# A change to a kernel

A Trainium2 kernel in raw Bass. Each change is traced through the code before it is run; then its result is given, and at the end why.

## The inputs

From the reference program:

~~~python
kernel_name = 'mk_flamingo_gated_d2_seqx_r8_961d6b'
~~~

The reference program's inputs, by name, type and shape:

~~~text
x: float32 [16, 128, 128]
ctx_768: float32 [16, 128, 96]
mask_BxS2_bf1: bool [16, 128]
g_xattn: float32 [2]
g_ffn: float32 [2]
L0_xattn_Wv: float32 [64, 128]
L0_xattn_bv: float32 [64]
L0_xattn_Wt: float32 [64, 96]
L0_xattn_bt: float32 [64]
L0_ffn_w_gate: float32 [512, 128]
L0_ffn_w_up: float32 [512, 128]
L0_ffn_w_down: float32 [128, 512]
L1_xattn_g_norm: float32 [128]
L1_xattn_null_kv: float32 [2, 64]
L1_xattn_Wq: float32 [128, 1024]
L1_xattn_Wkv: float32 [96, 2048]
L1_xattn_Wout: float32 [1024, 128]
L1_xattn_g_out: float32 [128]
L1_ffn_clip_x: float32 [1]
L1_ffn_clip_down: float32 [1]
L1_ffn_w_gate: float32 [352, 128]
L1_ffn_w_up: float32 [352, 128]
L1_ffn_w_down: float32 [128, 352]
~~~

## The kernel

This version passes the check below. Parts that the changes do not touch are left out, as marked.

~~~python
from contextlib import ExitStack
import concourse.bass as bass
from concourse import mybir
ALU = mybir.AluOpType
ACT = mybir.ActivationFunctionType
AX_X = mybir.AxisListType.X
AX_XY = mybir.AxisListType.XY
F32 = mybir.dt.float32
F32R = mybir.dt.float32r
BF16 = mybir.dt.bfloat16
U8 = mybir.dt.uint8
MAGIC = 12582912.0
LN_EPS = 1e-5
COS_EPS = 1e-8
SCALE_FLOOR = 1e-5
QMAX = 127.0
class Signal:
    def __init__(self, sem, per=0, start=0):
        self.sem, self.per, self.start = sem, per, start
    def at(self, k, turn=0):
        return turn * self.per + (k + self.start)
def flamingo_kernel(nc, x, ctx_in, mask, g_xattn, g_ffn, wv0, bv0, wt0, bt0, wg0, wu0, wd0, g_norm, null_kv,
                    wq, wkv, wout, g_out, clip_x, clip_down, wg1, wu1, wd1, out):
    B, S, D = x.shape
    CD = ctx_in.shape[2]
    H0 = wv0.shape[0]
    I0 = wg0.shape[0]
    INNER = wq.shape[1]
    DH = null_kv.shape[1]
    NH = INNER // DH
    I1 = wg1.shape[0]
    P = 128
    assert S == P and D == P and 2 * DH == P
    G = 4
    NG = B // G
    T = G * S
    C0 = I0 // P
    NCH = INNER // P
    HPU = 4
    UPT = 2 * NH // HPU
    NPAIR = B // 2
# ... lines 42 to 48 stand in the diff
    with es:
# ... lines 50 to 56 left out
        bank = [psum[:, n, :] for n in range(8)]
        gu_bank = [(bank[5], bank[6]), (bank[4], bank[2])]
        X = sb("X", [P, B, D])
        KT = sb("KT", [P, NCH, B * S])
        V = sb("V", [P, B, NH, VW])
        xT = sb("xT", [P, B * S])
        null_logit = sb("null_logit", [P, B, NH])
        ident = sb("ident", [P, P])
        ones = sb("ones", [P, P])
        half = sb("half", [P, 16])
        wvT0 = sb("wvT0", [P, H0])
        wtT0 = sb("wtT0", [CD, H0])
        nq = sb("nq", [P, NH])
        nw = sb("nw", [NH, D])
        wgT1 = sb("wgT1", [P, I1], BF16)
        wuT1 = sb("wuT1", [P, I1], BF16)
        wdT1 = sb("wdT1", [P, NC1, D], BF16)
        gout_bc = sb("gout_bc", [P, D])
        swd_bc = sb("swd_bc", [P, D])
        bcol = sb("bcol", [H0, 2])
        gn_col = sb("gn_col", [P, 1])
        tg = sb("tg", [P, 6])
        mcol = sb("mcol", [P, B])
        not_mcol = sb("not_mcol", [P, B])
        ms0 = sb("ms0", [P, 8])
        rs1 = sb("rs1", [P, 2, 8])
# ... lines 83 to 92 left out
        wkv_hi, wkv_lo = split.carve(2 * INNER, 0), split.carve(2 * INNER)
# ... lines 94 to 97 left out
        wgT0 = work.carve(I0 // 2, 0, BF16)
        wuT0 = work.carve(I0 // 2, None, BF16)
        wdT0 = work.carve(I0 // 2, None, BF16).rearrange("p (c d) -> p c d", c=C0)
# ... lines 101 to 118 left out
        wq_f = work.carve(INNER, 7700)
        Sx = [work.carve(HPU * (S + 1), n * HPU * (S + 1)).rearrange("p (h k) -> p h k", h=HPU) for n in range(4)]
        PTs = [work.carve(HPU * S) for _ in range(2)]
        on = [work.carve(HPU * DH) for _ in range(2)]
        oTs = [work.carve(2 * S) for _ in range(2)]
        pnT = work.carve(2 * S)[0:NH, :]
        yS = work.carve(2 * D).rearrange("p (b d) -> p b d", b=2)
        assert work.at <= FREE_EARLY
        qT = work.carve(NCH * 2 * S, FREE_EARLY).rearrange("p (c t) -> p c t", c=NCH)
# ... lines 128 to 153 stand in the diff
        Hh = KT[:, 1:1 + NC1, :]
        ud = work.carve(T, 0).rearrange("p (b d) -> p b d", b=G)
        xq1 = work.carve(T // 2, None, BF16)
        sg1 = [work.carve(T) for _ in range(2)]
# ... lines 158 to 191 left out
        hgm = sb("hgm", [P, NG * NC1])
        g1 = sb("g1", [P, 2])
        gx = sb("gx", [1, 2])
        sx = sb("sx", [P, 4])
# ... lines 196 to 205 stand in the diff
        cm_done = sig("cm_done", 1)
# ... lines 207 to 298 left out
        def bcast(col, n):
            k = col.shape[1]
            return col.rearrange("p (k o) -> p k o", o=1).to_broadcast([P, k, n])
# ... lines 302 to 327 left out
        def _(sp):
            def load(dst, src, signal_):
# ... lines 330 to 354 stand in the diff
                sp.dma_start(ctx_g, ctx_v[:, bass.ds(i * G, G), :]).then_inc(ctx_loaded.sem, 16)
# ... lines 356 to 359 left out
            def keys(turn, hg):
                slot = 2 * (hg % 2)
                sp.dma_start(kTs[:, slot:slot + 2, :],
                             KT[:, 2 * hg:2 * hg + 2, bass.ds(turn * (2 * S), 2 * S)]).then_inc(k_copied[hg].sem, 16)
# ... lines 364 to 379 left out
        def _(pool):
# ... lines 381 to 383 left out
            pool.memset(ident[:, :], 0.0).then_inc(consts.sem, 1)
            pool.memset(ones[:, :], 1.0).then_inc(consts.sem, 1)
            pool.memset(half[:, :], -0.5).then_inc(consts.sem, 1)
            pool.memset(nvb, 0.0).then_inc(consts.sem, 1)
# ... lines 388 to 391 left out
            for k in range(2):
                if k > 0:
                    pool.wait_ge(setup_p.sem, setup_p.at(k))
# ... lines 395 to 414 stand in the diff
                pool.tensor_copy(xs_hi, src).then_inc(xs_hi_ready.sem, 1)
                pool.wait_ge(xs_hi_ready.sem, xs_hi_ready.at(1 if turn is None else 2, 0 if turn is None else turn))
                settle(pool)
                pool.tensor_tensor(xs_lo, src, xs_hi.bitcast(F32), ALU.subtract).then_inc(xs_ready.sem, 1)
# ... lines 419 to 424 stand in the diff
                    pool.tensor_copy(cm_g[:, :, CD:CD + 1].rearrange("p b o -> p (b o)"),
# ... lines 426 to 431 stand in the diff
                if s is None:
                    pool.wait_ge(kv_done.sem, kv_done.at(0, NG))
                    split_x(None, 0)
                if f is not None:
                    pool.wait_ge(hscale.sem, hscale.at(4, f))
                    settle(pool)
                    for b in range(G):
                        pool.tensor_scalar(hbuf[:, b, :], hbuf[:, b, :], hs[:, b:b + 1], MAGIC, ALU.mult,
                                           ALU.add).then_inc(uh_ready.sem, 1)
# ... lines 441 to 479 left out
            with pool.Fori(0, NG // 2) as i:
                for p in range(2):
# ... lines 482 to 484 left out
                    pool.tensor_tensor(xp, xp, yo[p], ALU.add).then_inc(e_out.sem, 1)
        @block.scalar
        def _(act):
# ... lines 488 to 491 left out
            def load(dst, src):
# ... lines 493 to 531 stand in the diff
                if j < NCH:
                    act.activation(KT[:, j, bass.ds(i * T, T)], src, ACT.Copy).then_inc(kv_out.sem, 1)
                else:
                    b, hf = (j - NCH) // 2, (j - NCH) % 2
# ... lines 536 to 544 stand in the diff
                               ACT.Copy).then_inc(q_out.sem, 1)
            def silu(f, b):
# ... lines 547 to 549 left out
                act.activation(hbuf[:, b, :], gu_bank[b % 2][0], ACT.Silu, scale=dqg[:, b:b + 1]).then_inc(silu_done.sem, 1)
            def h_quantised(f, b):
# ... lines 552 to 556 left out
                act.activation(hqT[b % 2].rearrange("p c t -> p (c t)"), bank[5 + b % 2], ACT.Identity,
                               bias=-MAGIC).then_inc(hqT_ready.sem, 1)
            def a_step(s, f):
                att, ffn = s is not None, f is not None
# ... lines 561 to 563 left out
                if not att:
                    act.wait_ge(kv_done.sem, kv_done.at(0, NG))
                    act.activation(wq_hi, wq_f, ACT.Copy).then_inc(wq_split.sem, 1)
                if att:
                    act.wait_ge(ctx_tr.sem, ctx_tr.at(1, s))
                    act.activation(ctxT[0:CD, :], bank[0][0:CD, :], ACT.Copy).then_inc(ctxT_ready.sem, 1)
                    act.wait_ge(ctx_tr.sem, ctx_tr.at(2, s))
# ... lines 571 to 580 stand in the diff
                    act.activation(sq[0:H0, :], t_sb[0:H0, :], ACT.Square).then_inc(sqt_ready.sem, 1)
                    act.wait_ge(vT_done.sem, vT_done.at(1, s))
                    act.activation(v_sb[0:H0, :], bank[3][0:H0, :], ACT.Identity,
# ... lines 584 to 589 stand in the diff
                    act.wait_ge(norm2_done.sem, norm2_done.at(1, s))
# ... lines 591 to 596 stand in the diff
                else:
                    q_evac(1, 0, 0, bank[0])
                    q_evac(2, 0, 1, bank[1])
                if ffn:
# ... lines 601 to 607 left out
                if ffn:
# ... lines 609 to 614 stand in the diff
                    for j in range(7, 12):
                        kv_evac(s, j)
                if ffn:
                    act.wait_ge(xtr3_done.sem, xtr3_done.at(1, f))
                    act.activation(xT[:, bass.ds(f * T, T)], bank[3], ACT.Identity,
                                   scale=gn_col[:, 0:1]).then_inc(xT_ready.sem, 1)
                if att:
                    kv_evac(s, 12)
                    act.wait_ge(xtr_done.sem, xtr_done.at(2, s))
                    act.activation(xqT, bank[3], ACT.Identity, bias=-MAGIC).then_inc(xqT_ready.sem, 1)
                    kv_evac(s, 13)
                if ffn:
                    act.wait_ge(nT_done.sem, nT_done.at(1, f))
                    act.activation(nT[0:NH, :], bank[2][0:NH, :], ACT.Copy).then_inc(nT_ready.sem, 1)
# ... lines 629 to 631 left out
                if ffn:
# ... lines 633 to 638 stand in the diff
                    m = (k - 3) % UPT
# ... lines 640 to 642 left out
                    act.activation(oTs[m % 2], bank[6][:, 0:2 * S], ACT.Copy).then_inc(ot_out.sem, 1)
                if k == 3 and not first:
                    act.wait_ge(pnt_done.sem, pnt_done.at(0, turn))
                    act.activation(pnT, bank[6][0:NH, 0:2 * S], ACT.Copy).then_inc(pnt_out.sem, 1)
# ... lines 647 to 663 left out
            def d_step(s, f):
                if f is not None:
                    act.activation(table_out[:, :], sx[:, 0:1], ACT.Silu)
                    for c, (a, m) in enumerate(CHUNKS1):
# ... lines 668 to 670 left out
                        act.activation(sg1[c % 2][0:m, :], bank[1 + 2 * c][0:m, :], ACT.Silu,
                                       scale=dq1[0:m, 0, c:c + 1]).then_inc(d_silu.sem, 1)
# ... lines 673 to 687 left out
        def _(pe):
# ... lines 689 to 692 left out
            def transpose(dst, src):
                m = src.shape[0]
                return pe.transpose(dst, src, ident[0:m, 0:m])
            def product3(dst, a_hi, a_lo, b_hi, b_lo):
                pe.matmul(dst, a_hi, b_hi, start=True, stop=False)
# ... lines 698 to 733 stand in the diff
                if j < NCH:
                    w = slice(j * P, (j + 1) * P)
                    ins = product3(dst, wkv_hi[0:CD + 1, w], wkv_lo[0:CD + 1, w], ca_hi[0:CD + 1, :], ca_lo[0:CD + 1, :])
# ... lines 737 to 760 left out
            def gate_up(f, b):
# ... lines 762 to 772 left out
                pe.matmul(up, xqT[:, b * S:(b + 1) * S], wuT0, start=True, stop=True).then_inc(gu_done.sem, 1)
# ... lines 774 to 780 left out
            def a_step(s, f):
                att, ffn = s is not None, f is not None
                if ffn:
                    gate_up(f, 0)
# ... lines 785 to 790 stand in the diff
                    pe.wait_ge(kv_out.sem, kv_out.at(0, s))
                    for b in range(G):
                        ins = transpose(bank[1][0:CD + 1, b * S:(b + 1) * S], cm_g[:, b, :])
# ... lines 794 to 796 left out
                if att:
# ... lines 798 to 803 left out
                    pe.matmul(bank[0][0:H0, :], wtT0[:, :], ctxT[0:CD, :], start=True, stop=True).then_inc(tT_done.sem, 1)
                    pe.wait_ge(xnT_ready.sem, xnT_ready.at(1, s))
# ... lines 806 to 813 stand in the diff
                    gate_up(f, 3)
# ... lines 815 to 820 stand in the diff
                        pe.wait_ge(h_ready.sem, h_ready.at(4, f))
                    for b in range(G):
                        tk = slice(b * S, (b + 1) * S)
                        ins = pe.matmul(bank[2][:, tk], v_sb[0:H0, tk], t_sb[0:H0, tk], start=True, stop=True)
# ... lines 825 to 848 left out
                if ffn:
                    pe.wait_ge(silu_done.sem, silu_done.at(G, f))
                    down(f, 0)
# ... lines 852 to 862 stand in the diff
                    kv(s, 8)
                if ffn:
# ... lines 865 to 884 left out
                if ffn:
# ... lines 886 to 888 left out
                    pe.matmul(bank[2][0:NH, :], nq[:, :], xT[:, bass.ds(f * T, T)], start=True, stop=True).then_inc(nT_done.sem, 1)
# ... lines 890 to 892 left out
                if ffn:
                    pe.wait_ge(nT_ready.sem, nT_ready.at(1, f))
                    settle(pe)
# ... lines 896 to 901 stand in the diff
                if not tail:
# ... lines 903 to 906 left out
                    for j in range(HPU):
                        rows = slice(DH * (j % 2), DH * (j % 2) + DH)
# ... lines 909 to 1013 left out
        def _(dve):
# ... lines 1015 to 1019 left out
# ... lines 1020 to 1080 stand in the diff
                settle(dve)
                for b in range(G):
                    dve.bn_stats(st_[:, b, :], row(g, b)).then_inc(signal_.sem, 1)
# ... lines 1084 to 1100 left out
            def a_step(s, f):
                att, ffn = s is not None, f is not None
                cw = cosw.rearrange("p b d -> p (b d)")
# ... lines 1104 to 1115 stand in the diff
                if ffn:
                    h_product(f, 1)
                    h_max(f, 0)
                if att:
                    dve.wait_ge(ca_hi_ready.sem, ca_hi_ready.at(1, s))
                    dve.tensor_tensor(ca_lo[0:CD + 1, :], bank[1][0:CD + 1, :], ca_hi[0:CD + 1, :].bitcast(F32),
# ... lines 1122 to 1135 stand in the diff
                    dve.tensor_tensor(hc[:, :], hm[:, :], dqu[:, :], ALU.mult).then_inc(hscale.sem, 1)
                    dve.wait_ge(hscale.sem, hscale.at(1, f))
                    dve.tensor_scalar(hc[:, :], hc[:, :], SCALE_FLOOR, 1.0 / QMAX, ALU.max, ALU.mult).then_inc(hscale.sem, 1)
                    dve.wait_ge(hscale.sem, hscale.at(2, f))
                    dve.reciprocal(hr[:, :], hc[:, :]).then_inc(hscale.sem, 1)
# ... lines 1141 to 1168 left out
                if att:
                    dve.wait_ge(rstd_done.sem, rstd_done.at(2, s))
# ... lines 1171 to 1176 stand in the diff
                if att:
                    dve.wait_ge(quant_step.sem, quant_step.at(1, s))
                    dve.tensor_scalar(dq[:, :], am[:, :], SCALE_FLOOR, 1.0 / QMAX, ALU.max, ALU.mult).then_inc(quant_step.sem, 1)
                    dve.wait_ge(quant_step.sem, quant_step.at(2, s))
                    dve.reciprocal(qi[:, :], dq[:, :]).then_inc(quant_step.sem, 1)
                    dve.tensor_scalar(dqg[:, :], dq[:, :], ms0[:, 3:4], None, ALU.mult)
                    dve.tensor_scalar(dqu[:, :], dq[:, :], ms0[:, 4:5], None, ALU.mult).then_inc(quant_step.sem, 1)
                    dve.wait_ge(quant_step.sem, quant_step.at(4, s))
# ... lines 1185 to 1190 stand in the diff
                now, before = not tail, has(2, k, first, tail)
                sim = psum[:, 2 * (k % 2):2 * (k % 2) + 2, 0:2 * S].rearrange("p a (c t) -> p c a t", c=2)
                m = (k - 2) % UPT
                o = bank[5][:, 0:HPU * VW].rearrange("p (h e) -> p h e", h=HPU)
                if now:
                    dve.wait_ge(sim_done.sem, sim_done.at(k + 1, turn))
                    dve.tensor_reduce(mx[:, :].rearrange("p (c a) -> p c a", a=2), sim, AX_X, ALU.max).then_inc(max_done.sem, 1)
# ... lines 1198 to 1279 left out
            def d_max(f, c):
                m = CHUNKS1[c][1]
                dve.wait_ge(d_h.sem, d_h.at(c + 1, f))
                return dve.tensor_reduce(hgm[0:m, bass.ds(f * NC1 + c, 1)], Hh[0:m, c, bass.ds(f * T, T)], AX_X, ALU.max,
                                         apply_absolute_value=True)
# ... lines 1285 to 1305 left out
            with dve.Fori(0, NG // 2) as i:
                for p in range(2):
                    dve.wait_ge(e_u.sem, e_u.at(p + 1, i))
                    for c0, c1, m in parts:
                        ins = dve.tensor_scalar(uh[p][0:m, c0:c1, :], uh[p][0:m, c0:c1, :], MAGIC + QMAX,
                                                MAGIC - QMAX - 1.0, ALU.min, ALU.max)
                    ins.then_inc(e_cl.sem, 1)
                    dve.wait_ge(e_cl.sem, e_cl.at(p + 1, i))
                    dve.wait_ge(e_down.sem, e_down.at(p - 1, i))
# ... lines 1315 to 1320 stand in the diff
                                      swd_bc[:, :].rearrange("p (o d) -> p o d", o=1).to_broadcast([P, G, D]),
# ... lines 1322 to 1326 left out
def kernel(**inputs):
# ... lines 1328 to 1332 left out
    for name in _INS:
# ... lines 1334 to 1337 left out
        args.append(nc.dram_tensor(f"in_{name}", a.shape, mybir.dt.from_np(a.dtype), kind="ExternalInput").ap())
    shape = inputs['x'].shape
    args.append(nc.dram_tensor("out_x", shape, F32, kind="ExternalOutput").ap())
# ... lines 1341 to 1343 left out
~~~

## The check

Each version is built for the chip and then run in the instruction-level simulator with its race detector on. The run must end, and the outputs must be finite and agree with the reference within bounds. A version can fail by a data race, a semaphore race, a deadlock, NaN or inf, wrong values, a read of memory that it has not written, or a refusal by the build. The simulator fills memory that was never written with NaN and refuses most reads of bytes that still belong to an earlier tile.

## Change 1, to the kernel above

~~~diff
--- before.py
+++ after.py
@@ -42,7 +42,8 @@
     VW = DH + 1
     CHUNKS1 = [(0, 128), (128, 128), (256, I1 - 256)]
     NC1 = len(CHUNKS1)
-    SMALL_LOADS = 11
+    SMALL_LOADS = 8
+    W1_LOADS = 5
     SETUP_V = 18
     ATT_SCALE = float(DH) ** -0.5
     es = ExitStack()
@@ -128,26 +129,33 @@
         kTs = work.carve(4 * 2 * S).rearrange("p (c t) -> p c t", c=4)
         assert work.at <= 7700
         wo = work.carve(NCH * D, 7700).rearrange("p (c d) -> p c d", c=NCH)
-        KTf = KT[:, :, :].rearrange("p c t -> p (c t)")
         kat = [0]
         def stage(cols):
-            a = KTf[:, kat[0]:kat[0] + cols]
+            room = B * S - T
+            assert cols <= room
+            if kat[0] % room + cols > room:
+                kat[0] += room - kat[0] % room
+            c, at = divmod(kat[0], room)
             kat[0] += cols
-            return a
-        wkv_f = stage(2 * INNER)
+            return KT[:, c, T + at:T + at + cols]
+        wkv_f = []
+        w0 = []
+        for _ in range(2):
+            wkv_f.append(stage(INNER))
+            w0.append(stage(I0))
+        wo_f = stage(NCH * D).rearrange("p (c d) -> p c d", c=NCH)
+        w0.append(stage(I0))
+        prod = stage(INNER)
         nk_bc = stage(DH)
-        prod = stage(INNER)
-        wo_f = stage(NCH * D).rearrange("p (c d) -> p c d", c=NCH)
         wL0 = stage(P)
         wT0 = stage(CD)
-        w0 = [stage(I0) for _ in range(3)]
+        nv_col = stage(1)
+        ex = stage(2)
+        gates = stage(6)
         w1 = [stage(NC1 * P) for _ in range(2)] + [stage(I1)]
+        go_f = stage(D)
         u1 = [stage(NC1 * P) for _ in range(2)] + [stage(I1)]
         nvb = stage(NCH * NH).rearrange("p (c h) -> p c h", c=NCH)
-        nv_col = stage(1)
-        go_f = stage(D)
-        ex = stage(2)
-        gates = stage(6)
         mask_f = stage(S)[0:B, :]
         mask_u8 = stage(S // 4)[0:B, :].bitcast(U8)
         XN = KT[:, 0, :].rearrange("p (b d) -> p b d", b=B)
@@ -196,10 +204,11 @@
         dq1 = sb("dq1", [P, 2, NC1])
         sig = signal
         waits_met = sig("waits_met")
-        ld_small, ld_l0, ld_w0, ld_x, ld_wq, ld_wkv, ld_w1, ld_wo = (sig("ld_" + n) for n in (
-            "small", "l0", "w0", "x", "wq", "wkv", "w1", "wo"))
+        ld_mask, ld_bias, ld_small, ld_l0, ld_w0, ld_x0, ld_x, ld_wq, ld_wkv, ld_w1, ld_wo = (
+            sig("ld_" + n) for n in ("mask", "bias", "small", "l0", "w0", "x0", "x", "wq", "wkv", "w1", "wo"))
         ctx_loaded = sig("ctx_loaded", 16, start=0)
         stored = sig("stored")
+        wkv_hi_done, wkv_lo_done = sig("wkv_hi_done"), sig("wkv_lo_done")
         consts = sig("consts")
         ident_ready = sig("ident_ready")
         setup_v, setup_a, setup_t, setup_p = (sig("setup_" + n) for n in ("vector", "scalar", "tensor", "pool"))
@@ -330,25 +339,27 @@
                 sp.dma_start(dst, src).then_inc(signal_.sem, 16)
             x_v = x.rearrange("b s d -> s b d")
             ctx_v = ctx_in.rearrange("b s d -> s b d")
-            load(X[:, 0:G, :], x_v[:, 0:G, :], ld_x)
+            load(X[:, 0:G, :], x_v[:, 0:G, :], ld_x0)
             load(wL0[0:H0, :], wv0, ld_l0)
             load(wT0[0:H0, :], wt0, ld_l0)
+            load(wkv_f[0][0:CD, :], wkv[:, 0:INNER], ld_wkv)
+            load(wkv_f[0][CD:CD + 1, :].rearrange("p (h e) -> p h e", h=NH),
+                 null_kv[0:1, :].rearrange("o (h e) -> o h e", h=1).to_broadcast([1, NH, DH]), ld_wkv)
             for n, w in enumerate((wg0, wu0)):
                 load(w0[n].rearrange("p (c d) -> p c d", c=C0), w.rearrange("(c p) d -> p c d", p=P), ld_w0)
             load(w0[2], wd0, ld_w0)
-            load(wkv_f[0:CD, :], wkv, ld_wkv)
-            load(wkv_f[CD:CD + 1, 0:INNER].rearrange("p (h e) -> p h e", h=NH),
-                 null_kv[0:1, :].rearrange("o (h e) -> o h e", h=1).to_broadcast([1, NH, DH]), ld_wkv)
+            load(wkv_f[1][0:CD, :], wkv[:, INNER:2 * INNER], ld_wkv)
             load(wq_f, wq, ld_wq)
             load(nk_bc, null_kv[0:1, :].to_broadcast([P, DH]), ld_wq)
-            load(X[:, G:B, :], x_v[:, G:B, :], ld_x)
             sp.wait_ge(setup_v.sem, setup_v.at(1))
             for n, w in enumerate((wg1, wu1)):
-                for c, (a, m) in enumerate(CHUNKS1):
-                    load(w1[n][0:m, c * P:(c + 1) * P], w[a:a + m, :], ld_w1)
+                load(w1[n][:, 0:2 * P].rearrange("p (c d) -> p c d", c=2), w[0:2 * P, :].rearrange("(c p) d -> p c d", p=P),
+                     ld_w1)
+                load(w1[n][0:I1 - 2 * P, 2 * P:3 * P], w[2 * P:I1, :], ld_w1)
             load(w1[2], wd1, ld_w1)
             wo_v = wout.rearrange("(c p) d -> p c d", p=P)
             load(wo_f, wo_v, ld_wo)
+            load(X[:, G:B, :], x_v[:, G:B, :], ld_x)
             with sp.Fori(1, NG) as i:
                 sp.wait_ge(ctx_tr.sem, ctx_tr.at(0, i))
                 settle(sp)
@@ -395,20 +406,21 @@
                 pool.affine_select(out=nvb[DH * k:DH * k + DH], in_=nvb[DH * k:DH * k + DH],
                                    compare_op=ALU.not_equal, fill=1.0, base=-k, pattern=[[-2, NCH], [1, NH]],
                                    channel_multiplier=0).then_inc(setup_p.sem, 1)
-            pool.wait_ge(ld_small.sem, ld_small.at(16 * SMALL_LOADS))
-            pool.wait_ge(setup_p.sem, setup_p.at(2))
-            pool.tensor_scalar(nvb, nvb, nv_col, None, ALU.mult).then_inc(setup_p.sem, 1)
-            pool.wait_ge(ld_wq.sem, ld_wq.at(32))
-            pool.tensor_tensor(prod.rearrange("p (h e) -> p h e", h=NH), wq_f.rearrange("p (h e) -> p h e", h=NH),
-                               nk_bc.rearrange("p (o e) -> p o e", o=1).to_broadcast([P, NH, DH]),
-                               ALU.mult).then_inc(setup_p.sem, 1)
-            pool.wait_ge(setup_v.sem, setup_v.at(3))
-            pool.tensor_copy(V[:, :, :, DH:VW].rearrange("p b h o -> p b (h o)"), bcast(mcol[:, :], NH)).then_inc(setup_p.sem, 1)
             def rsqrt(src, mid_buf, dst, scale, eps, n, mid, done, k_mid, turn):
                 settle(pool)
                 pool.tensor_scalar(mid_buf, src, scale, eps, ALU.mult, ALU.add).then_inc(mid.sem, 1)
                 pool.wait_ge(mid.sem, mid.at(k_mid, turn))
                 pool.tensor_tensor(dst, mid_buf, half[:, 0:n], ALU.pow).then_inc(done.sem, 1)
+            def prepare_weights():
+                pool.wait_ge(ld_small.sem, ld_small.at(16 * SMALL_LOADS))
+                pool.wait_ge(setup_p.sem, setup_p.at(2))
+                pool.tensor_scalar(nvb, nvb, nv_col, None, ALU.mult).then_inc(setup_p.sem, 1)
+                pool.wait_ge(ld_wq.sem, ld_wq.at(32))
+                pool.tensor_tensor(prod.rearrange("p (h e) -> p h e", h=NH), wq_f.rearrange("p (h e) -> p h e", h=NH),
+                                   nk_bc.rearrange("p (o e) -> p o e", o=1).to_broadcast([P, NH, DH]),
+                                   ALU.mult).then_inc(setup_p.sem, 1)
+                pool.wait_ge(setup_v.sem, setup_v.at(3))
+                pool.tensor_copy(V[:, :, :, DH:VW].rearrange("p b h o -> p b (h o)"), bcast(mcol[:, :], NH)).then_inc(setup_p.sem, 1)
             def split_x(turn, pair):
                 pool.wait_ge(q_done.sem, q_done.at(0 if turn is None else 4, 0 if turn is None else turn))
                 src = xT[:, bass.ds(pair * (2 * S), 2 * S)]
@@ -419,6 +431,9 @@
             def a_step(s, f):
                 if s is not None:
                     pool.wait_ge(ctx_loaded.sem, ctx_loaded.at(16, s))
+                    if f is None:
+                        pool.wait_ge(setup_v.sem, setup_v.at(3))
+                        pool.wait_ge(setup_p.sem, setup_p.at(2))
                     pool.wait_ge(ctx_tr.sem, ctx_tr.at(0, s))
                     settle(pool)
                     pool.tensor_tensor(cm_g[:, :, 0:CD], ctx_g, bcast(mcol[:, bass.ds(s * G, G)], CD), ALU.mult)
@@ -426,6 +441,8 @@
                                      not_mcol[:, bass.ds(s * G, G)]).then_inc(cm_done.sem, 1)
                     pool.wait_ge(stats.sem, stats.at(2 * G, s))
                     rsqrt(mv[:, :, 1], ve[:, :], rstd[:, :], 1.0, LN_EPS, G, ve_done, rstd_done, 1, s)
+                    if f is None:
+                        prepare_weights()
                     for k in range(2):
                         pool.wait_ge(norm2_out.sem, norm2_out.at(k + 1, s))
                         pool.tensor_tensor(rn[:, k, :], n2[:, k, :], half[:, 0:G], ALU.pow).then_inc(rnorm.sem, 1)
@@ -493,39 +510,43 @@
                 act.dma_start(dst, src).then_inc(ld_small.sem, 16)
             ctx_v = ctx_in.rearrange("b s d -> s b d")
             row = "(o n) -> o n"
-            load(mask_u8, mask)
             act.dma_start(ctx_g, ctx_v[:, 0:G, :]).then_inc(ctx_loaded.sem, 16)
+            act.dma_start(mask_u8, mask).then_inc(ld_mask.sem, 16)
+            act.dma_start(bcol[:, 0:1], bv0.rearrange("(n o) -> n o", o=1)).then_inc(ld_bias.sem, 16)
+            act.dma_start(bcol[:, 1:2], bt0.rearrange("(n o) -> n o", o=1)).then_inc(ld_bias.sem, 16)
             load(gates[:, 0:2], g_xattn.rearrange(row, o=1).to_broadcast([P, 2]))
             load(gates[:, 2:4], g_ffn.rearrange(row, o=1).to_broadcast([P, 2]))
             load(gates[:, 4:5], clip_x.rearrange(row, o=1).to_broadcast([P, 1]))
             load(gates[:, 5:6], clip_down.rearrange(row, o=1).to_broadcast([P, 1]))
-            load(bcol[:, 0:1], bv0.rearrange("(n o) -> n o", o=1))
-            load(bcol[:, 1:2], bt0.rearrange("(n o) -> n o", o=1))
             load(gn_col[:, :], g_norm.rearrange("(n o) -> n o", o=1))
-            load(go_f, g_out.rearrange(row, o=1).to_broadcast([P, D]))
             nv = null_kv[1:2, :].rearrange("o n -> n o")
             load(nv_col[0:DH, :], nv)
             load(nv_col[DH:P, :], nv)
-            act.wait_ge(ld_small.sem, ld_small.at(16 * SMALL_LOADS))
-            act.activation(tg[:, 0:4], gates[:, 0:4], ACT.Tanh).then_inc(setup_a.sem, 1)
-            act.activation(ex, gates[:, 4:6], ACT.Exp, scale=-1.0).then_inc(setup_a.sem, 1)
+            load(go_f, g_out.rearrange(row, o=1).to_broadcast([P, D]))
             act.wait_ge(setup_t.sem, setup_t.at(2))
-            act.activation(wvT0[:, :], bank[0][:, 0:H0], ACT.Copy)
-            act.activation(wtT0[:, :], bank[0][0:CD, H0:2 * H0], ACT.Copy).then_inc(setup_a.sem, 1)
-            act.wait_ge(ld_wkv.sem, ld_wkv.at(32))
-            act.activation(wkv_hi[0:CD + 1, 0:INNER], wkv_f[0:CD + 1, 0:INNER], ACT.Copy)
-            act.activation(wkv_hi[0:CD, INNER:2 * INNER], wkv_f[0:CD, INNER:2 * INNER], ACT.Copy).then_inc(setup_a.sem, 1)
-            for n, w in enumerate((wgT0, wuT0, wdT0)):
-                act.wait_ge(setup_t.sem, setup_t.at(4 + n))
-                dst = w if n < 2 else w.rearrange("p c d -> p (c d)")
-                act.activation(dst, bank[2 + n], ACT.Identity, bias=-MAGIC).then_inc(setup_a.sem, 1)
-            for n, w in enumerate((wgT1, wuT1)):
-                act.wait_ge(setup_t.sem, setup_t.at(7 + n))
-                act.activation(w[:, :], bank[5 + n][:, 0:I1], ACT.Identity, bias=-MAGIC).then_inc(setup_a.sem, 1)
-            act.wait_ge(setup_t.sem, setup_t.at(9))
-            for c, (a, m) in enumerate(CHUNKS1):
-                ins = act.activation(wdT1[0:m, c, :], bank[7][0:m, c * P:(c + 1) * P], ACT.Identity, bias=-MAGIC)
-            ins.then_inc(setup_a.sem, 1)
+            act.activation(wvT0[:, :], bank[3][:, 0:H0], ACT.Copy)
+            act.activation(wtT0[:, :], bank[3][0:CD, H0:2 * H0], ACT.Copy).then_inc(setup_a.sem, 1)
+            def split_wkv(n):
+                rows = CD + 1 - n
+                act.wait_ge(ld_wkv.sem, ld_wkv.at(16 * 3))
+                act.activation(wkv_hi[0:rows, n * INNER:(n + 1) * INNER], wkv_f[n][0:rows, :], ACT.Copy).then_inc(wkv_hi_done.sem, 1)
+            def gate_functions():
+                act.wait_ge(ld_small.sem, ld_small.at(16 * SMALL_LOADS))
+                act.activation(tg[:, 0:4], gates[:, 0:4], ACT.Tanh).then_inc(setup_a.sem, 1)
+                act.activation(ex, gates[:, 4:6], ACT.Exp, scale=-1.0).then_inc(setup_a.sem, 1)
+            def ternary_out():
+                for n, w in enumerate((wgT0, wuT0, wdT0)):
+                    act.wait_ge(setup_t.sem, setup_t.at(4 + n))
+                    dst = w if n < 2 else w.rearrange("p c d -> p (c d)")
+                    act.activation(dst, bank[4 + n], ACT.Identity, bias=-MAGIC).then_inc(setup_a.sem, 1)
+            def int8_out():
+                for n, w in enumerate((wgT1, wuT1)):
+                    act.wait_ge(setup_t.sem, setup_t.at(7 + n))
+                    act.activation(w[:, :], bank[4 + n][:, 0:I1], ACT.Identity, bias=-MAGIC).then_inc(setup_a.sem, 1)
+                act.wait_ge(setup_t.sem, setup_t.at(9))
+                for c, (a, m) in enumerate(CHUNKS1):
+                    ins = act.activation(wdT1[0:m, c, :], bank[6][0:m, c * P:(c + 1) * P], ACT.Identity, bias=-MAGIC)
+                ins.then_inc(setup_a.sem, 1)
             def kv_evac(i, j):
                 act.wait_ge(kv_done.sem, kv_done.at(j + 1, i))
                 src = bank[(1, 7)[j % 2]]
@@ -536,9 +557,6 @@
                     n = NH // 2
                     dst = V[:, bass.ds(i * G + b, 1), n * hf:n * hf + n, 0:DH].rearrange("p o h e -> p (o h) e")
                     act.activation(dst, src.rearrange("p (h e) -> p h e", h=n), ACT.Copy).then_inc(kv_out.sem, 1)
-            act.wait_ge(setup_v.sem, setup_v.at(SETUP_V))
-            act.wait_ge(setup_t.sem, setup_t.at(11))
-            act.wait_ge(setup_p.sem, setup_p.at(5))
             def q_evac(count, turn, hg, src):
                 act.wait_ge(q_done.sem, q_done.at(count, turn))
                 act.activation(qT[:, 2 * hg:2 * hg + 2, :], src.rearrange("p (c t) -> p c t", c=2),
@@ -571,10 +589,14 @@
                     act.activation(ca_hi[0:CD + 1, :], bank[1][0:CD + 1, :], ACT.Copy).then_inc(ca_hi_ready.sem, 1)
                 if ffn:
                     silu(f, 1)
+                else:
+                    split_wkv(0)
                 if att:
                     act.wait_ge(xtr_done.sem, xtr_done.at(1, s))
                     act.activation(xnT, bank[3], ACT.Copy).then_inc(xnT_ready.sem, 1)
                     act.wait_ge(tT_done.sem, tT_done.at(1, s))
+                    if not ffn:
+                        act.wait_ge(ld_bias.sem, ld_bias.at(32))
                     act.activation(t_sb[0:H0, :], bank[0][0:H0, :], ACT.Identity,
                                    bias=bcol[:, 1:2]).then_inc(t_ready.sem, 1)
                     act.wait_ge(t_ready.sem, t_ready.at(1, s))
@@ -584,6 +606,8 @@
                                    bias=bcol[:, 0:1]).then_inc(v_ready.sem, 1)
                 if ffn:
                     silu(f, 2)
+                else:
+                    split_wkv(1)
                 if att:
                     kv_evac(s, 0)
                     act.wait_ge(v_ready.sem, v_ready.at(1, s))
@@ -591,6 +615,9 @@
                     act.activation(sq[0:H0, :], v_sb[0:H0, :], ACT.Square).then_inc(sqv_ready.sem, 1)
                 if ffn:
                     silu(f, 3)
+                else:
+                    gate_functions()
+                    ternary_out()
                 if att:
                     for j in range(1, 5):
                         kv_evac(s, j)
@@ -609,6 +636,8 @@
                     h_quantised(f, 2)
                 if att:
                     kv_evac(s, 6)
+                    if not ffn:
+                        int8_out()
                 if ffn:
                     h_quantised(f, 3)
                 if att:
@@ -633,6 +662,10 @@
                     act.wait_ge(ntr_done.sem, ntr_done.at(1, f))
                     act.activation(null_logit[:, bass.ds(f * G, G), :].rearrange("p b h -> p (b h)"),
                                    bank[2][:, 0:G * NH], ACT.Copy).then_inc(null_ready.sem, 1)
+                else:
+                    act.wait_ge(setup_v.sem, setup_v.at(SETUP_V))
+                    act.wait_ge(setup_t.sem, setup_t.at(11))
+                    act.wait_ge(setup_p.sem, setup_p.at(5))
             run_a(act, a_step)
             def c_step(turn, k, first=False, last=False, tail=False):
                 if has(3, k, first, tail):
@@ -698,36 +731,41 @@
                 pe.matmul(dst, a_hi, b_lo, start=False, stop=False)
                 return pe.matmul(dst, a_lo, b_hi, start=False, stop=True)
             pe.wait_ge(ident_ready.sem, ident_ready.at(1))
+            pe.wait_ge(ld_l0.sem, ld_l0.at(32))
             pe.wait_ge(setup_v.sem, setup_v.at(2))
             transpose(bank[1][:, 0:B], mask_f).then_inc(setup_t.sem, 1)
-            pe.wait_ge(ld_l0.sem, ld_l0.at(32))
-            transpose(bank[0][:, 0:H0], wL0[0:H0, :])
-            transpose(bank[0][0:CD, H0:2 * H0], wT0[0:H0, :]).then_inc(setup_t.sem, 1)
-            pe.wait_ge(setup_v.sem, setup_v.at(4))
-            pe.matmul(bank[7][:, 0:3], ones[:, :], ms0[:, 0:3], start=True, stop=True).then_inc(setup_t.sem, 1)
-            pe.wait_ge(setup_v.sem, setup_v.at(8))
-            for n in range(3):
-                for c in range(C0):
-                    ins = transpose(bank[2 + n][:, c * P:(c + 1) * P], w0[n][:, c * P:(c + 1) * P])
+            transpose(bank[3][:, 0:H0], wL0[0:H0, :])
+            transpose(bank[3][0:CD, H0:2 * H0], wT0[0:H0, :]).then_inc(setup_t.sem, 1)
+            def weight_sums():
+                pe.wait_ge(setup_v.sem, setup_v.at(4))
+                pe.matmul(bank[4][:, 0:3], ones[:, :], ms0[:, 0:3], start=True, stop=True).then_inc(setup_t.sem, 1)
+            def ternary_transposes():
+                pe.wait_ge(setup_v.sem, setup_v.at(8))
+                for n in range(3):
+                    for c in range(C0):
+                        ins = transpose(bank[4 + n][:, c * P:(c + 1) * P], w0[n][:, c * P:(c + 1) * P])
+                    ins.then_inc(setup_t.sem, 1)
+            def int8_transposes():
+                pe.wait_ge(setup_v.sem, setup_v.at(16))
+                for n in range(2):
+                    pe.wait_ge(setup_a.sem, setup_a.at(4 + n))
+                    for c, (a, m) in enumerate(CHUNKS1):
+                        ins = transpose(bank[4 + n][:, a:a + m], u1[n][0:m, c * P:(c + 1) * P])
+                    ins.then_inc(setup_t.sem, 1)
+                pe.wait_ge(setup_a.sem, setup_a.at(6))
+                for c, (a, m) in enumerate(CHUNKS1):
+                    ins = transpose(bank[6][0:m, c * P:(c + 1) * P], u1[2][:, a:a + m])
                 ins.then_inc(setup_t.sem, 1)
-            pe.wait_ge(setup_v.sem, setup_v.at(16))
-            for n in range(2):
-                for c, (a, m) in enumerate(CHUNKS1):
-                    ins = transpose(bank[5 + n][:, a:a + m], u1[n][0:m, c * P:(c + 1) * P])
+            def null_values_out():
+                pe.wait_ge(setup_p.sem, setup_p.at(3))
+                pe.wait_ge(ld_wo.sem, ld_wo.at(16))
+                pe.wait_ge(setup_a.sem, setup_a.at(7))
+                for c in range(NCH):
+                    ins = pe.matmul(bank[4][0:NH, 0:D], nvb[:, c, :], wo_f[:, c, :], start=(c == 0), stop=(c == NCH - 1))
                 ins.then_inc(setup_t.sem, 1)
-            for c, (a, m) in enumerate(CHUNKS1):
-                ins = transpose(bank[7][0:m, c * P:(c + 1) * P], u1[2][:, a:a + m])
-            ins.then_inc(setup_t.sem, 1)
-            pe.wait_ge(setup_p.sem, setup_p.at(3))
-            pe.wait_ge(ld_wo.sem, ld_wo.at(16))
-            pe.wait_ge(setup_a.sem, setup_a.at(3))
-            for c in range(NCH):
-                ins = pe.matmul(bank[0][0:NH, 0:D], nvb[:, c, :], wo_f[:, c, :], start=(c == 0), stop=(c == NCH - 1))
-            ins.then_inc(setup_t.sem, 1)
-            pe.matmul(bank[1][:, 0:D], rs1[:, 0, 6:7].to_broadcast([P, P]), ident[:, :], start=True,
-                      stop=True).then_inc(setup_t.sem, 1)
-            pe.wait_ge(setup_v.sem, setup_v.at(SETUP_V))
-            pe.wait_ge(setup_a.sem, setup_a.at(10))
+                pe.wait_ge(setup_a.sem, setup_a.at(8))
+                pe.matmul(bank[5][:, 0:D], rs1[:, 0, 6:7].to_broadcast([P, P]), ident[:, :], start=True,
+                          stop=True).then_inc(setup_t.sem, 1)
             def kv(i, j):
                 pe.wait_ge(kv_out.sem, kv_out.at(max(j - 1, 0), i))
                 dst = bank[(1, 7)[j % 2]]
@@ -785,6 +823,9 @@
                 if att:
                     pe.wait_ge(cm_done.sem, cm_done.at(1, s))
                     pe.wait_ge(cos_step.sem, cos_step.at(0, s))
+                    if not ffn:
+                        pe.wait_ge(setup_v.sem, setup_v.at(3))
+                        pe.wait_ge(setup_a.sem, setup_a.at(1))
                     for b in range(G):
                         ins = transpose(bank[0][0:CD, b * S:(b + 1) * S], ctx_g[:, b, :])
                     ins.then_inc(ctx_tr.sem, 1)
@@ -806,8 +847,12 @@
                     pe.matmul(bank[3][0:H0, :], wvT0[:, :], xnT, start=True, stop=True).then_inc(vT_done.sem, 1)
                 if ffn:
                     gate_up(f, 2)
+                else:
+                    weight_sums()
                 if att:
                     pe.wait_ge(ca_lo_ready.sem, ca_lo_ready.at(1, s))
+                    if not ffn:
+                        pe.wait_ge(wkv_lo_done.sem, wkv_lo_done.at(1))
                     kv(s, 0)
                     norms(s, 0, sqt_ready)
                 if ffn:
@@ -815,6 +860,8 @@
                 if att:
                     kv(s, 1)
                     norms(s, 1, sqv_ready)
+                    if not ffn:
+                        ternary_transposes()
                     kv(s, 2)
                     pe.wait_ge(v_ready.sem, v_ready.at(1, s))
                     if ffn:
@@ -852,11 +899,16 @@
                     h_transposes(f, 2)
                 if att:
                     kv(s, 6)
+                    if not ffn:
+                        int8_transposes()
                 if ffn:
                     down(f, 1)
                     h_transposes(f, 3)
                 if att:
                     kv(s, 7)
+                    if not ffn:
+                        null_values_out()
+                        pe.wait_ge(wkv_lo_done.sem, wkv_lo_done.at(2))
                 if ffn:
                     down(f, 2)
                 if att:
@@ -896,6 +948,9 @@
                     for b in range(G):
                         ins = transpose(bank[2][:, b * NH:(b + 1) * NH], nT[0:NH, b * S:(b + 1) * S])
                     ins.then_inc(ntr_done.sem, 1)
+                else:
+                    pe.wait_ge(setup_v.sem, setup_v.at(SETUP_V))
+                    pe.wait_ge(setup_a.sem, setup_a.at(9))
             run_a(pe, a_step)
             def c_step(turn, k, first=False, last=False, tail=False):
                 b, hg = k % 2, k // 2
@@ -1020,61 +1075,67 @@
             for k in range(2):
                 dve.memset(w1[k][96:P, 2 * P:3 * P], 1.0)
             dve.memset(hgm[:, :], 0.0).then_inc(setup_v.sem, 1)
-            dve.wait_ge(ld_small.sem, ld_small.at(16 * SMALL_LOADS))
+            dve.wait_ge(ld_mask.sem, ld_mask.at(16))
             dve.tensor_copy(mask_f, mask_u8).then_inc(setup_v.sem, 1)
             dve.wait_ge(setup_t.sem, setup_t.at(1))
             dve.tensor_scalar(not_mcol[:, :], bank[1][:, 0:B], -1.0, 1.0, ALU.mult, ALU.add)
             dve.tensor_copy(mcol[:, :], bank[1][:, 0:B]).then_inc(setup_v.sem, 1)
-            dve.wait_ge(ld_w0.sem, ld_w0.at(48))
-            for k in range(3):
-                ins = dve.tensor_reduce(ms0[:, k:k + 1], w0[k], AX_X, ALU.add, apply_absolute_value=True)
-            ins.then_inc(setup_v.sem, 1)
-            dve.wait_ge(setup_t.sem, setup_t.at(3))
-            dve.tensor_scalar(ms0[:, 3:6], bank[7][:, 0:3], 1.0 / (I0 * D), SCALE_FLOOR, ALU.mult,
-                              ALU.max).then_inc(setup_v.sem, 1)
-            dve.wait_ge(setup_v.sem, setup_v.at(5))
-            dve.reciprocal(ms0[:, 0:3], ms0[:, 3:6]).then_inc(setup_v.sem, 1)
-            dve.wait_ge(setup_v.sem, setup_v.at(6))
-            for k in range(3):
-                ins = dve.tensor_scalar(w0[k], w0[k], ms0[:, k:k + 1], 1.0, ALU.mult, ALU.min)
-            ins.then_inc(setup_v.sem, 1)
-            dve.wait_ge(setup_v.sem, setup_v.at(7))
-            for k in range(3):
-                ins = dve.tensor_scalar(w0[k], w0[k], -1.0, MAGIC, ALU.max, ALU.add)
-            ins.then_inc(setup_v.sem, 1)
-            dve.wait_ge(setup_a.sem, setup_a.at(4))
-            dve.tensor_tensor(ms0[:, 6:7], ms0[:, 5:6], tg[:, 2:3], ALU.mult)
-            dve.tensor_tensor(wkv_lo[0:CD + 1, 0:INNER], wkv_f[0:CD + 1, 0:INNER],
-                              wkv_hi[0:CD + 1, 0:INNER].bitcast(F32), ALU.subtract)
-            dve.tensor_tensor(wkv_lo[0:CD, INNER:2 * INNER], wkv_f[0:CD, INNER:2 * INNER],
-                              wkv_hi[0:CD, INNER:2 * INNER].bitcast(F32), ALU.subtract).then_inc(setup_v.sem, 1)
-            dve.wait_ge(setup_p.sem, setup_p.at(4))
-            dve.tensor_reduce(nq[:, :], prod.rearrange("p (h e) -> p h e", h=NH), AX_X, ALU.add).then_inc(setup_v.sem, 1)
-            dve.tensor_scalar(gout_bc[:, :], go_f, tg[:, 1:2], None, ALU.mult)
-            dve.tensor_scalar(tg[:, 4:6], ex, 1.0, None, ALU.add).then_inc(setup_v.sem, 1)
-            dve.wait_ge(setup_v.sem, setup_v.at(11))
-            dve.reciprocal(tg[:, 4:6], tg[:, 4:6]).then_inc(setup_v.sem, 1)
-            dve.wait_ge(ld_w1.sem, ld_w1.at(16 * 7))
-            for k in range(2):
-                dve.tensor_reduce(rs1[:, 0, 3 * k:3 * k + 3], w1[k].rearrange("p (c d) -> p c d", c=NC1), AX_X,
-                                  ALU.max, apply_absolute_value=True)
-            dve.tensor_reduce(rs1[:, 0, 6:7], w1[2], AX_X, ALU.max, apply_absolute_value=True).then_inc(setup_v.sem, 1)
-            dve.wait_ge(setup_v.sem, setup_v.at(13))
-            dve.tensor_scalar(rs1[:, 0, 0:7], rs1[:, 0, 0:7], 1.0 / QMAX, None, ALU.mult).then_inc(setup_v.sem, 1)
-            dve.wait_ge(setup_v.sem, setup_v.at(14))
-            dve.reciprocal(rs1[:, 1, 0:7], rs1[:, 0, 0:7]).then_inc(setup_v.sem, 1)
-            dve.wait_ge(setup_v.sem, setup_v.at(15))
-            for k in range(2):
-                for c in range(NC1):
-                    dve.tensor_scalar(u1[k][:, c * P:(c + 1) * P], w1[k][:, c * P:(c + 1) * P],
-                                      rs1[:, 1, 3 * k + c:3 * k + c + 1], MAGIC, ALU.mult, ALU.add)
-            dve.tensor_scalar(u1[2], w1[2], rs1[:, 1, 6:7], MAGIC, ALU.mult, ALU.add).then_inc(setup_v.sem, 1)
-            dve.wait_ge(setup_t.sem, setup_t.at(10))
-            dve.tensor_copy(nw[:, :], bank[0][0:NH, 0:D]).then_inc(setup_v.sem, 1)
-            dve.wait_ge(setup_t.sem, setup_t.at(11))
-            dve.tensor_scalar(swd_bc[:, :], bank[1][:, 0:D], tg[:, 3:4], None, ALU.mult).then_inc(setup_v.sem, 1)
-            dve.wait_ge(setup_v.sem, setup_v.at(SETUP_V))
-            dve.wait_ge(ld_x.sem, ld_x.at(32))
+            def split_wkv(n):
+                rows, cols = CD + 1 - n, slice(n * INNER, (n + 1) * INNER)
+                dve.wait_ge(wkv_hi_done.sem, wkv_hi_done.at(n + 1))
+                dve.tensor_tensor(wkv_lo[0:rows, cols], wkv_f[n][0:rows, :], wkv_hi[0:rows, cols].bitcast(F32),
+                                  ALU.subtract).then_inc(wkv_lo_done.sem, 1)
+            def weight_sums():
+                dve.wait_ge(ld_w0.sem, ld_w0.at(48))
+                for k in range(3):
+                    ins = dve.tensor_reduce(ms0[:, k:k + 1], w0[k], AX_X, ALU.add, apply_absolute_value=True)
+                ins.then_inc(setup_v.sem, 1)
+            def ternary_weights():
+                dve.wait_ge(setup_t.sem, setup_t.at(3))
+                dve.tensor_scalar(ms0[:, 3:6], bank[4][:, 0:3], 1.0 / (I0 * D), SCALE_FLOOR, ALU.mult,
+                                  ALU.max).then_inc(setup_v.sem, 1)
+                dve.wait_ge(setup_v.sem, setup_v.at(5))
+                dve.reciprocal(ms0[:, 0:3], ms0[:, 3:6]).then_inc(setup_v.sem, 1)
+                dve.wait_ge(setup_v.sem, setup_v.at(6))
+                for k in range(3):
+                    ins = dve.tensor_scalar(w0[k], w0[k], ms0[:, k:k + 1], 1.0, ALU.mult, ALU.min)
+                ins.then_inc(setup_v.sem, 1)
+                dve.wait_ge(setup_v.sem, setup_v.at(7))
+                for k in range(3):
+                    ins = dve.tensor_scalar(w0[k], w0[k], -1.0, MAGIC, ALU.max, ALU.add)
+                ins.then_inc(setup_v.sem, 1)
+            def gated_mean():
+                dve.wait_ge(setup_a.sem, setup_a.at(2))
+                dve.tensor_tensor(ms0[:, 6:7], ms0[:, 5:6], tg[:, 2:3], ALU.mult).then_inc(setup_v.sem, 1)
+            def small_weights():
+                dve.wait_ge(setup_a.sem, setup_a.at(3))
+                dve.wait_ge(setup_p.sem, setup_p.at(4))
+                dve.tensor_reduce(nq[:, :], prod.rearrange("p (h e) -> p h e", h=NH), AX_X, ALU.add).then_inc(setup_v.sem, 1)
+                dve.tensor_scalar(gout_bc[:, :], go_f, tg[:, 1:2], None, ALU.mult)
+                dve.tensor_scalar(tg[:, 4:6], ex, 1.0, None, ALU.add).then_inc(setup_v.sem, 1)
+                dve.wait_ge(setup_v.sem, setup_v.at(11))
+                dve.reciprocal(tg[:, 4:6], tg[:, 4:6]).then_inc(setup_v.sem, 1)
+            def int8_weights():
+                dve.wait_ge(ld_w1.sem, ld_w1.at(16 * W1_LOADS))
+                for k in range(2):
+                    dve.tensor_reduce(rs1[:, 0, 3 * k:3 * k + 3], w1[k].rearrange("p (c d) -> p c d", c=NC1), AX_X,
+                                      ALU.max, apply_absolute_value=True)
+                dve.tensor_reduce(rs1[:, 0, 6:7], w1[2], AX_X, ALU.max, apply_absolute_value=True).then_inc(setup_v.sem, 1)
+                dve.wait_ge(setup_v.sem, setup_v.at(13))
+                dve.tensor_scalar(rs1[:, 0, 0:7], rs1[:, 0, 0:7], 1.0 / QMAX, None, ALU.mult).then_inc(setup_v.sem, 1)
+                dve.wait_ge(setup_v.sem, setup_v.at(14))
+                dve.reciprocal(rs1[:, 1, 0:7], rs1[:, 0, 0:7]).then_inc(setup_v.sem, 1)
+                dve.wait_ge(setup_v.sem, setup_v.at(15))
+                for k in range(2):
+                    for c in range(NC1):
+                        dve.tensor_scalar(u1[k][:, c * P:(c + 1) * P], w1[k][:, c * P:(c + 1) * P],
+                                          rs1[:, 1, 3 * k + c:3 * k + c + 1], MAGIC, ALU.mult, ALU.add)
+                dve.tensor_scalar(u1[2], w1[2], rs1[:, 1, 6:7], MAGIC, ALU.mult, ALU.add).then_inc(setup_v.sem, 1)
+            def null_values():
+                dve.wait_ge(setup_t.sem, setup_t.at(10))
+                dve.tensor_copy(nw[:, :], bank[4][0:NH, 0:D]).then_inc(setup_v.sem, 1)
+                dve.wait_ge(setup_t.sem, setup_t.at(11))
+                dve.tensor_scalar(swd_bc[:, :], bank[5][:, 0:D], tg[:, 3:4], None, ALU.mult).then_inc(setup_v.sem, 1)
             def row(g, b):
                 return X[:, bass.ds(g * G + b, 1), :].rearrange("p o d -> p (o d)")
             def ln_stats(g, st_, mv_, signal_, base):
@@ -1104,12 +1165,16 @@
                 if att:
                     if ffn:
                         dve.wait_ge(xn3_ready.sem, xn3_ready.at(0, f))
+                    else:
+                        dve.wait_ge(ld_x0.sem, ld_x0.at(16))
                     ln_stats(s, st, mv, stats, 0)
                     dve.wait_ge(rstd_done.sem, rstd_done.at(1, s))
                     dve.wait_ge(u_ready.sem, u_ready.at(0, s))
                     ln_scale(s, xn, mv, rstd, xn_ready)
                 if ffn:
                     h_product(f, 0)
+                else:
+                    weight_sums()
                 if not att:
                     dve.wait_ge(wq_split.sem, wq_split.at(1))
                     dve.tensor_tensor(wq_lo, wq_f, wq_hi.bitcast(F32), ALU.subtract).then_inc(wq_split.sem, 1)
@@ -1122,14 +1187,23 @@
                                       ALU.subtract).then_inc(ca_lo_ready.sem, 1)
                 if ffn:
                     h_product(f, 2)
+                else:
+                    split_wkv(0)
+                    ternary_weights()
                 if att:
                     norm2_copy(s, 0)
+                    if not ffn:
+                        split_wkv(1)
                 if ffn:
                     h_product(f, 3)
                     h_max(f, 1)
                     h_max(f, 2)
                 if att:
                     norm2_copy(s, 1)
+                    if not ffn:
+                        gated_mean()
+                        small_weights()
+                        int8_weights()
                 if ffn:
                     h_max(f, 3).then_inc(hmax_done.sem, 1)
                     dve.wait_ge(hmax_done.sem, hmax_done.at(1, f))
@@ -1171,6 +1245,8 @@
                     ln_scale(s, xn, mv, rstd, xn_ready)
                     dve.wait_ge(xn_ready.sem, xn_ready.at(2, s))
                     dve.tensor_reduce(am[:, :], xn, AX_X, ALU.max, apply_absolute_value=True).then_inc(quant_step.sem, 1)
+                if not ffn:
+                    null_values()
                 if ffn:
                     dve.wait_ge(rstd3_done.sem, rstd3_done.at(1, f))
                     ln_scale(f, xn3, mv3, rstd3, xn3_ready)
@@ -1185,6 +1261,8 @@
                     for b in range(G):
                         ins = dve.tensor_scalar(u[:, b, :], xn[:, b, :], qi[:, b:b + 1], MAGIC, ALU.mult, ALU.add)
                     ins.then_inc(u_ready.sem, 1)
+                    if not ffn:
+                        dve.wait_ge(ld_x.sem, ld_x.at(16))
             run_a(dve, a_step)
             def c_step(turn, k, first=False, last=False, tail=False):
                 b, hg = k % 2, k // 2
@@ -1315,6 +1393,7 @@
                     for c0, c1, m in parts:
                         ins = dve.tensor_scalar(hq1[p][0:m, c0:c1, :], uh[p][0:m, c0:c1, :], MAGIC, None, ALU.subtract)
                     ins.then_inc(e_hq.sem, 1)
+                for p in range(2):
                     dve.wait_ge(e_down.sem, e_down.at(p + 1, i))
                     dve.wait_ge(e_out.sem, e_out.at(p - 1, i))
                     dve.tensor_tensor(yo[p], bank[p].rearrange("p (b d) -> p b d", b=G),
~~~

### Trace

1. Hunks in order.
   - Constants: `SMALL_LOADS` 11 to 8, new `W1_LOADS = 5`.
   - Staging: pieces now sit at columns `T + at` of KT chunks, and `wkv_f` becomes two pieces.
   - Signals: `ld_mask`, `ld_bias`, `ld_x0`, `wkv_hi_done` and `wkv_lo_done` are new.
   - SP: loads are reordered, w1 loads are merged, and X rows G:B come last.
   - Pool: `prepare_weights` moves into the first `a_step`, with new waits on setup_v and setup_p.
   - ACT: loads are reordered; wvT0/wtT0 come from bank 3; `split_wkv`, `gate_functions`, `ternary_out` and `int8_out` run inside step 0.
   - PE: l0 transposes use bank 3; the other setup work uses banks 4, 5, 6 inside step 0.
   - DVE: setup is cut into functions called in step 0.
   - Phase E on DVE: one `p` loop becomes two.

2. Staging sizes. `q_done.at(4, ...)` and kv indices reaching 13 point to NCH = 8, so INNER = 1024 and NH = 16. The old flat staging then needed about 8500 columns, so B = 8 (8192 columns) would not have fitted, and B = 16 does. T = 512, room = 2048 - 512 = 1536. Does `assert cols <= room` hold? The largest piece is 1024, so it does.
   - With I0 = 512, chunk 0 holds wkv_f[0] 0..1024 and w0[0] 1024..1536, chunk 1 the second pair, chunk 2 wo_f and w0[2].
   - Chunk 3 holds prod, nk_bc, wL0, wT0, nv_col, ex and gates, 1321 columns. The next 384 does not fit and moves to chunk 4: w1 and go_f.
   - u1 would pass 1536 again and opens chunk 5, with nvb and the mask. Six of eight chunks are used, and no piece crosses a chunk end.

3. Do step 0 key writes hit staged weights? `kv_evac` writes `KT[:, j, bass.ds(i * T, T)]`; for i = 0 this is columns 0..512, while staging begins at T = 512. For i = 1 the write is at 512..1024, on staged bytes. ACT issues it only after `setup_v.at(SETUP_V)`, `setup_t.at(11)` and `setup_p.at(5)` at the end of step 0. These cover the DVE, PE and Pool readers, and ACT's own accesses to wkv_f, gates and ex too, because DVE waited `wkv_hi_done` 2 and `setup_a` 3 before it raised setup_v 18.

4. DMA counts. ld_small: gates 4, gn_col 1, nv_col 2, go_f 1, which is 8. ld_w1: two per matrix plus wd1, 5. ld_wkv: 3, and the wait is 48. ld_bias: 2, wait 32. ld_w0: 3, wait 48. ld_x0 and ld_x: one each, wait 16. Every wait takes the full total, as the Trainium skill's DMA page demands for landed data. The merged w1 load steps its blocks on the DRAM side, and the SBUF partition stays dim 0. The memset of rows 96:P precedes it through `setup_v.at(1)`.

5. setup_v renumbering: hgm 1, mask 2, mcol 3, sums 4, mean 5, reciprocal 6, ternary 7 and 8, `gated_mean` 9, nq 10, tg add 11, reciprocal 12, int8 13 to 16, nw 17, swd 18. `SETUP_V = 18` and the waits at 11, 13, 14, 15 agree. setup_a: wtT0 1, Tanh 2, Exp 3, ternary 4, 5, 6, int8 7, 8, 9. `gated_mean` waits 2 for tg and `small_weights` waits 3 for ex; PE's final wait is 9. setup_t stays 1 to 11 in PE program order. setup_p stays 1 to 5.

6. PSUM reuse, bank by bank.
   - Bank 4: sums are read by DVE before v5; transposes wait v8; int8 waits a4; null values wait a7.
   - Bank 5: ternary, int8 after a5, swd after a8.
   - Bank 6: ternary wdT0, then wdT1 after a6.
   - Bank 3: weight transposes are read by ACT before a1, and PE waits `setup_a.at(1)` before any step 0 transpose.
   - Bank 1: the mask is read by DVE before v3, which PE waits for too.
   - Step 1's `gate_up` uses banks 5, 6, 4, 2; PE has waited v18 and a9 first.
   The bodies of `norms` and some cosine lines are left out, so their banks cannot be confirmed.

7. Could the interleaving deadlock? PE `weight_sums` waits v4. DVE produces it after `ln_scale`, whose rstd comes from Pool before `prepare_weights`, so nothing in front needs that PE point. PE `kv(s, 0)` waits ca_lo and wkv_lo 1; ACT writes the hi half right after ca_hi, and DVE subtracts it after ca_lo. DVE `ternary_weights` waits t3, already issued by PE ahead of kv 0. PE `ternary_transposes` waits v8, which precedes `norm2_copy(s, 0)`.

8. Later in step 0, ACT runs split 1, kv_evac 0, sqv, `gate_functions`, then `ternary_out` on t4..t6. PE issues those before kv 2, and kv 2 needs only kv_out 1. DVE `split_wkv(1)` needs hi 2, which ACT makes after vT_done, before kv_evac 0. `small_weights` waits p4; Pool reaches it before its norm2 waits. PE kv 6, then `int8_transposes` on v16; DVE makes v16 after `norm2_copy(s, 1)`, `gated_mean` and `small_weights`. ACT evacuates 6, then waits t7..t9, already next on PE. PE kv 7 waits kv_out 6, then null values wait a7 and a8. DVE `null_values` waits t10 and t11, and PE needs u_ready only afterwards. No cycle appears in printed lines.

9. Operand readiness. wkv_hi is covered for PE through DVE's hi wait followed by wkv_lo_done; `kv(s, 8)` follows wkv_lo 2. rows = CD + 1 - n gives CD + 1 and CD, as in the old halves. PE reads ctx_g after cm_done, which follows Pool's ctx_loaded wait. DVE no longer waits v18 itself; is swd_bc safe? After `null_values`, DVE waits `quant_step.at(2)`, raised by a later instruction of its own FIFO, so the write is complete long before phase E. X rows G:B are gated by `ld_x.at(16)` at the end of step 0.

10. V columns: Pool's ones column is `DH:VW` and ACT writes `0:DH`. The bytes are disjoint, and Pool needs mcol only, covered by v3.

11. Phase E. The first loop at p = 1 waits `e_down.at(0, i)`, which is the previous trip only, so it does not need the current down 0. It then issues e_hq 2. The second loop waits `e_down.at(1, i)` and `e_out.at(-1, i)`, then 2 and 0; these order yo and bank[p] as before. Pool's printed loop makes only e_out. A hang would need e_u 2 to wait on yo 0; the producer of e_u is left out. The two banks are distinct, so delaying the read of bank 0 overwrites nothing in view.

12. Weighing: counts, banks, stage bytes and cross-engine order all agree. The riskiest new access is the staged weights sharing KT with live key writes, closed by `return KT[:, c, T + at:T + at + cols]` and ACT's three waits before step 1. What remains is the unseen `norms` banks and the unseen e_u producer. The forecast is a pass.

Verdict before the run: it passes the check (chance of passing: 82 in 100).

### Result

The version passed the check.

## Why change 1 passed

A near version failed with a data race:

~~~text
RaceCondition: Serialization hazard (Pool instruction with Q7 core 0 reading SBUF partitions 64-79 then Pool instruction with Q7 core 4 reading SBUF partitions 64-79): the earlier instruction is Pool instruction #12 and engine Pool is only synchronized with Pool instructions through #11 when the current instruction issues; two Q7 cores both reading, or both writing, the same 16 SBUF partitions at the same time can corrupt data and hang the Pool engine (seen on trn2 hardware). Make the Pool engine wait for the earlier instruction's completion before it issues the current one.
Earlier instruction:
[cut]
~~~

From that version to this one:

~~~diff
--- before.py
+++ after.py
@@ -434,4 +434,5 @@
                     if f is None:
                         pool.wait_ge(setup_v.sem, setup_v.at(3))
+                        pool.wait_ge(setup_p.sem, setup_p.at(2))
                     pool.wait_ge(ctx_tr.sem, ctx_tr.at(0, s))
                     settle(pool)
~~~

Change 1 takes the last part of the Pool setup, from the `ld_small` wait to the copy into `V`, and puts it in `prepare_weights()`, called after the first `rsqrt`. Its `pool.wait_ge(setup_p.sem, setup_p.at(2))` therefore no longer stands before the context products.

The setup instructions in front are the two `affine_select` calls on `nvb[DH * k:DH * k + DH]`. `2 * DH == P` gives DH = 64, so for k = 1 the operand starts at partition 64. Since cores count from the start partition, core 0 reads 64-79. The next `pool.tensor_tensor(cm_g[:, :, 0:CD], ctx_g, ...)` starts at partition 0, where core 4 reads 64-79.

The near version lacked only the early `setup_p.at(2)` wait, and its message names exactly this core pair. It reports Pool synchronized only through #11, with #12 outstanding. That #12 is the second `affine_select`, and the later one the `ctx_g` product, is likely, because the message's instruction text is cut.

The added wait needs both increments, so it holds Pool until the second select completes. The other waits there concern DVE, the context load and a zero count of `ctx_tr`. The rule on two cores reading the same partitions comes from the message; the Trainium skill's GPSIMD page adds that consecutive Pool instructions are no barrier between cores. In the kernel before the change, the setup block's own `setup_p.at(2)` wait protected this spot.

On a chip. No chip run of this version is shown, and a pass in the simulator leaves that open.

The trace in hindsight. The forecast rested on steps 4 to 9, which recount the semaphores and cross-engine order correctly. None of them tests Pool against Pool: step 1 records "new waits on setup_v and setup_p", step 5 only says setup_p stays 1 to 5, and step 12 names the staged weights in KT as the riskiest access. The wait that separates core 0 from core 4 on partitions 64-79 was never examined, so the reasons for the pass are incomplete. Step 6 rested on the left-out `norms` body and step 11 on the left-out producer of `e_u`. The run settles both doubts for the simulator: no bank conflict and no hang appeared.

To carry over. When a block of Pool setup moves behind other Pool work, check the waits it carried: if neighbouring Pool instructions start at different partitions, their Q7 cores map differently, and where two cores would then read, or write, the same partitions, the later instruction must wait for the earlier one's completion.
